# A change to a kernel

A Trainium2 kernel in Tile for eight cores. Each change is traced through the code before it is run; then its result is given, and at the end why.

## The inputs

From the reference program:

~~~python
kernel_name = 'mk_prb_d1_jaxref_r8_148c53'
~~~

The reference program's inputs, by name, type and shape, before any split over the cores:

~~~text
L0_attn_x: bfloat16 [8, 256, 256]
L0_attn_w_qkv: bfloat16 [768, 256]
L0_attn_b_qkv: bfloat16 [768]
L0_attn_w_o: bfloat16 [256, 256]
L0_attn_b_o: bfloat16 [256]
L0_ffn_gate_w: bfloat16 [64, 256]
L0_ffn_w_gate_up: bfloat16 [64, 352, 256]
L0_ffn_w_down: bfloat16 [64, 256, 176]
L0_ffn_ws_gate_up: bfloat16 [704, 256]
L0_ffn_ws_down: bfloat16 [256, 352]
~~~

## The kernel

This version passes the check below.

~~~python
import concourse.bass as bass
from concourse import mybir
from concourse.libnrt import PhysicalAddress, get_dma_mask_from_physical, logical_to_physical_core_id
BF = mybir.dt.bfloat16
F32 = mybir.dt.float32
ALU = mybir.AluOpType
AF = mybir.ActivationFunctionType
ET = mybir.EngineType
GROUPS = [list(range(8))]
C = 48
NSL = 8 * C
BIG = 3.0e38
def input_shard_spec():
    ax = ("core_a", "core_b", "hbm")
    return {
        "L0_attn_x": (ax, None, None),
    }
def kernel(tc, ins, outs):
    Kern(tc, ins, outs[0]).run()
class Kern:
    def __init__(self, tc, ins, out):
        self.tc, self.nc, self.ins, self.out = tc, tc.nc, ins, out
    def f(self):
        return self.ps.tile([128, 512], F32, name="psb", tag="b")
    plan = ""
    def bank(self):
        w, self.plan = self.plan[:1] or "t", self.plan[1:]
        return w
    def b(self):
        w = self.bank()
        if w == "a":
            return self.accf.bitcast(BF)
        if w == "s":
            return self.ps.tile([128, 1024], BF, name="psh", tag="b")
        return self.pt.tile([128, 1024], BF, name="ptb", tag="t")
    def ft(self):
        w = self.bank()
        if w == "a":
            return self.accf
        if w == "s":
            return self.f()
        return self.pt.tile([128, 512], F32, name="ptf", tag="t")
    def warm(self, n):
        for _ in range(n):
            self.nc.tensor.matmul(self.accf, self.ones[:], self.wz[:], start=True, stop=True)
    def cp(self, eng, o, i):
        if eng is self.nc.scalar:
            eng.copy(o, i)
        else:
            eng.tensor_copy(o, i)
    def tile(self, shape, dt, name):
        return self.sb.tile(shape, dt, name=name)
    def loads(self):
        nc, ins, tile = self.nc, self.ins, self.tile
        S, A = nc.sync, nc.scalar
        self.x = tile([128, 2, 256], BF, "x")
        S.dma_start(out=self.x[:], in_=ins["L0_attn_x"].rearrange("o (t p) f -> p (o t) f", p=128))
        self.gw = tile([64, 256], BF, "gw")
        S.dma_start(out=self.gw[:], in_=ins["L0_ffn_gate_w"][:, :])
        self.wqkv = tile([128, 6, 256], BF, "wqkv")
        wq = ins["L0_attn_w_qkv"].rearrange("(t p) f -> p t f", p=128)
        S.dma_start(out=self.wqkv[:], in_=wq)
        bq = ins["L0_attn_b_qkv"]
        self.bqk16 = tile([128, 4], BF, "bqk16")
        self.wgu = ins["L0_ffn_w_gate_up"].rearrange("e (u r) f -> r e u f", u=2)
        self.wd = ins["L0_ffn_w_down"].rearrange("e (p i) f -> p e i f", i=2)
        self.wguA = tile([112, 8, 2, 256], BF, "wguA")
        self.wguB = tile([128, 8, 256], BF, "wguB")
        self.wdn = tile([128, 8, 2, 176], BF, "wdn")
        S.dma_start(out=self.bqk16[:], in_=bq[0:512].rearrange("(t p) -> p t", p=128))
        base = S.partition_id() * 8
        for ep in range(4):
            self.load_pair(base, ep)
            if ep == 0:
                self.bv = tile([128, 256], BF, "bv")
                S.dma_start(out=self.bv[:], in_=bq[512:768].rearrange("(o f) -> o f", o=1).broadcast_to([128, 256]))
            if ep == 1:
                self.wo = tile([128, 2, 256], BF, "wo")
                S.dma_start(out=self.wo[:], in_=ins["L0_attn_w_o"].rearrange("(p i) f -> p i f", i=2))
        self.wsg = tile([128, 6, 256], BF, "wsg")
        wsg = ins["L0_ffn_ws_gate_up"]
        S.dma_start(out=self.wsg[:, 0:5], in_=wsg[0:640].rearrange("(t p) f -> p t f", p=128))
        S.dma_start(out=self.wsg[:, 5], in_=wsg[576:704])
        self.wsd = tile([128, 2, 352], BF, "wsd")
        S.dma_start(out=self.wsd[:], in_=ins["L0_ffn_ws_down"].rearrange("(p i) f -> p i f", i=2))
        self.bo = tile([128, 256], BF, "bo")
        S.dma_start(out=self.bo[:], in_=ins["L0_attn_b_o"].rearrange("(o f) -> o f", o=1).broadcast_to([128, 256]))
    def load_pair(self, base, ep):
        S = self.nc.sync
        e2 = slice(2 * ep, 2 * ep + 2)
        src = bass.ds(base + 2 * ep, 2)
        for u in range(2):
            S.dma_start(out=self.wguA[:, e2, u], in_=self.wgu[0:112, src, u])
        for u in range(2):
            S.dma_start(out=self.wguB[64 * u:64 * u + 64, e2], in_=self.wgu[112:176, src, u])
        S.dma_start(out=self.wdn[:, e2], in_=self.wd[:, src])
    def consts(self):
        nc, tile = self.nc, self.tile
        P, V = nc.gpsimd, nc.vector
        self.ones = tile([128, 128], BF, "ones")
        V.memset(self.ones[:], 1.0)
        self.scre = tile([128, 2], F32, "scre")
        V.memset(self.scre[:], 0.0)
        self.nc.scalar.activation(self.scre[:], self.scre[:], AF.Exp)
        self.wz = tile([128, 512], BF, "wz")
        V.memset(self.wz[:], 0.0)
        self.mhalf = tile([128, 2], F32, "mhalf")
        V.memset(self.mhalf[:], -0.5)
        self.Lx = tile([128, 2, 66], F32, "Lx")
        V.memset(self.Lx[:, :, 64:66], BIG)
        self.vaug = tile([128, 2, 16, 17], BF, "vaug")
        V.memset(self.vaug[:, :, :, 16:17], 1.0)
        self.ident = tile([128, 128], BF, "ident")
        P.affine_select(out=self.ident[:], in_=self.ones[:], compare_op=ALU.is_equal, fill=0.0, base=0,
                        pattern=[[-1, 128]], channel_multiplier=1)
        self.pidx = tile([128, 2], mybir.dt.int32, "pidx")
        P.iota(self.pidx[:], pattern=[[16, 2]], base=0, channel_multiplier=1)
        self.cvi = tile([128, 2], mybir.dt.int32, "cvi")
        P.iota(self.cvi[:], pattern=[[128, 2]], base=0, channel_multiplier=1)
        self.tri = tile([128, 128], BF, "tri")
        P.affine_select(out=self.tri[:], in_=self.ones[:], compare_op=ALU.is_gt, fill=0.0, base=0,
                        pattern=[[1, 128]], channel_multiplier=-1)
        self.iota = tile([128, 32, 8], BF, "iota")
        P.iota(self.iota[:], pattern=[[1, 32], [0, 8]], base=-64, channel_multiplier=0,
               allow_small_or_imprecise_dtypes=True)
    def consts2(self):
        nc, tile = self.nc, self.tile
        P = nc.gpsimd
        self.thr = tile([128, 3, 64], F32, "thr")
        P.memset(self.thr[:, 0:2], 32.0)
        P.memset(self.thr[:, 2], float(C))
        self.cv = tile([128, 2, 256], BF, "cv")
        P.memset(self.cv[:], -64.0)
        self.at = tile([128, 2, 16, 16], BF, "at")
        P.memset(self.at[:], 0.0)
        self.a1 = [tile([128, C, 8], BF, "a1_%d" % i) for i in range(3)]
        for a1 in self.a1:
            P.memset(a1[0:64], 0.0)
    def parity(self):
        V, tile = self.nc.vector, self.tile
        pm = tile([128, 2], mybir.dt.int32, "pmi")
        V.tensor_scalar(pm[:], self.pidx[:], 16, None, ALU.bitwise_and)
        self.par = tile([128, 2], F32, "par")
        V.tensor_scalar(self.cvi[:], self.cvi[:], 3, None, ALU.arith_shift_right)
        self.cvf = tile([128, 2], F32, "cvf")
        V.tensor_copy(self.cvf[:], self.cvi[:])
        V.tensor_scalar(self.par[:], pm[:], 1.0 / 16.0, None, ALU.mult)
    def logits(self):
        nc, tile = self.nc, self.tile
        V, A, P, T = nc.vector, nc.scalar, nc.gpsimd, nc.tensor
        p1, p2 = self.b(), self.b()
        for h in range(2):
            for t in range(2):
                T.transpose(p1[:, h * 256 + t * 128:h * 256 + t * 128 + 128], self.x[:, t, h * 128:h * 128 + 128],
                            self.ident[:])
        for h in range(2):
            T.transpose(p2[:, h * 64:h * 64 + 64], self.gw[:, h * 128:h * 128 + 128], self.ident[0:64, 0:64])
        xg = tile([128, 512], BF, "xg")
        gwT = tile([128, 2, 64], BF, "gwT")
        A.copy(xg[:], p1[:, 0:512])
        V.tensor_copy(gwT[:].rearrange("p a b -> p (a b)"), p2[:, 0:128])
        self.stats_b()
        gT = [gwT[:, h] for h in range(2)]
        self.pl = pl = self.f()
        self.pg = self.f()
        self.warm(1)
        for h in range(2):
            T.matmul(self.pg[:, 0:64], self.ones[:], gT[h], start=(h == 0), stop=(h == 1))
        for t in range(2):
            for h in range(2):
                T.matmul(pl[:, t * 64:t * 64 + 64], xg[:, h * 256 + t * 128:h * 256 + t * 128 + 128], gT[h],
                         start=(h == 0), stop=(h == 1))
    def stats(self):
        nc, tile = self.nc, self.tile
        V, P = nc.vector, nc.gpsimd
        st6 = tile([128, 2, 6], F32, "st6")
        self.mv = mv = tile([128, 2, 2], F32, "mv")
        for t in range(2):
            V.bn_stats(st6[:, t], self.x[:, t])
        for t in range(2):
            V.bn_aggr(mv[:, t], st6[:, t])
    def stats_b(self):
        nc, tile, mv = self.nc, self.tile, self.mv
        V, P = nc.vector, nc.gpsimd
        var2 = tile([128, 2], F32, "var2")
        V.tensor_scalar(var2[:], mv[:, :, 1], 1e-5, None, ALU.add)
        self.nm = nm = tile([128, 2], F32, "nm")
        V.tensor_scalar(nm[:], mv[:, :, 0], -1.0, None, ALU.mult)
        self.rstd = rstd = tile([128, 2], F32, "rstd")
        P.tensor_tensor(rstd[:], var2[:], self.mhalf[:], ALU.pow)
    def topk(self):
        nc, tile = self.nc, self.tile
        V, A, pl, nm = nc.vector, nc.scalar, self.pl, self.nm
        sg = tile([128, 64], F32, "sgs")
        V.tensor_copy(sg[:], self.pg[:, 0:64])
        v8 = tile([128, 2, 8], F32, "v8")
        for t in range(2):
            V.scalar_tensor_tensor(self.Lx[:, t, 0:64], sg[:], nm[:, t:t + 1], pl[:, t * 64:t * 64 + 64], ALU.mult, ALU.add)
        for t in range(2):
            V.max(v8[:, t], self.Lx[:, t, 0:64])
        V.memset(v8[:, :, 6:8], BIG)
        rep = tile([128, 2, 66], F32, "rep")
        for t in range(2):
            V.match_replace(rep[:, t], v8[:, t], self.Lx[:, t], -BIG)
        self.M = M = tile([128, 2, 64], BF, "M")
        V.tensor_tensor(M[:], rep[:, :, 0:64], self.Lx[:, :, 0:64], ALU.not_equal)
        Mn = self.Mn = tile([128, 64], BF, "Mn")
        V.tensor_scalar(Mn[:], M[:, 1], -1.0, None, ALU.mult)
        self.nb = nb = tile([128, 2], F32, "nb")
        V.scalar_tensor_tensor(nb[:], v8[:, :, 0], -1.0, self.rstd[:], ALU.mult, ALU.mult)
        self.xn = xn = tile([128, 2, 256], BF, "xn")
        for t in range(2):
            nc.gpsimd.tensor_scalar(xn[:, t], self.x[:, t], nm[:, t:t + 1], self.rstd[:, t:t + 1], ALU.add, ALU.mult)
    def positions(self):
        nc, tile = self.nc, self.tile
        V, T, M = nc.vector, nc.tensor, self.M
        self.pp = pp = self.f()
        T.matmul(pp[:, 0:128], self.tri[:], M[:].rearrange("p t e -> p (t e)"), start=True, stop=True)
        T.matmul(pp[:, 128:256], self.ones[:], M[:].rearrange("p t e -> p (t e)"), start=True, stop=True)
        for t in range(2):
            T.matmul(pp[:, 256:320], self.ones[:], M[:, t], start=(t == 0), stop=(t == 1))
        Mn = self.Mn
        self.posm = posm = tile([128, 2, 8, 8], BF, "posm")
        for t in range(2):
            V.scalar_tensor_tensor(posm[:, t].rearrange("p j d -> p d j"),
                                   pp[:, t * 64:t * 64 + 64].rearrange("p (d j) -> p d j", d=8),
                                   (-64.0, 33.0)[t], (M[:, 0], Mn[:])[t].rearrange("p (d j) -> p d j", d=8),
                                   ALU.add, ALU.mult)
        self.S = tile([128, 2, 8, 32, 8], BF, "S")
    def onehot(self, jp):
        js = slice(2 * jp, 2 * jp + 2)
        for t in range(2):
            self.nc.vector.tensor_tensor(self.S[:, t, js], self.posm[:, t, js].unsqueeze(2).broadcast_to([128, 2, 32, 8]),
                                         self.iota[:].unsqueeze(1).broadcast_to([128, 2, 32, 8]), ALU.is_equal)
    def overflow(self):
        V, tile = self.nc.vector, self.tile
        self.over = tile([128, 3, 64], F32, "over")
        V.tensor_tensor(self.over[:], self.pp[:, 128:320].rearrange("p (a b) -> p a b", a=3), self.thr[:], ALU.is_gt)
        self.ovft = tile([128, 1], F32, "ovft")
        self.ovf = self.ovft[:]
    def exps(self):
        A, tile = self.nc.scalar, self.tile
        self.E = tile([128, 2, 64], F32, "E")
        self.Z = tile([128, 2], F32, "Z")
        for t in range(2):
            A.activation(self.E[:, t], self.Lx[:, t, 0:64], AF.Exp, bias=self.nb[:, t:t + 1], scale=self.rstd[:, t:t + 1],
                         accum_out=self.Z[:, t:t + 1])
    def weights(self):
        V, tile = self.nc.vector, self.tile
        over = self.over
        sm = tile([128, 2], F32, "sm")
        self.EM = EM = tile([128, 2, 64], F32, "EM")
        for t in range(2):
            V.scalar_tensor_tensor(EM[:, t], self.E[:, t], 0.0, self.M[:, t], ALU.add, ALU.mult, accum_out=sm[:, t:t + 1])
        V.reduce_max(self.ovf, over[:].rearrange("p a b -> p (a b)"), axis=mybir.AxisListType.X)
        den = tile([128, 2], F32, "den")
        V.scalar_tensor_tensor(den[:], self.Z[:], 1e-20, sm[:], ALU.mult, ALU.add)
        self.rden = tile([128, 2], F32, "rden")
        ok = tile([128, 1], F32, "ok")
        V.tensor_scalar(ok[:], self.ovf, -1.0, 1.0, ALU.mult, ALU.add)
        V.reciprocal(self.rden[:], den[:])
        self.rok = tile([128, 2], F32, "rok")
        V.tensor_scalar(self.rok[:], self.rden[:], ok[:, 0:1], None, ALU.mult)
    def weights_b(self):
        V, tile, EM, rok = self.nc.vector, self.tile, self.EM, self.rok
        self.W = tile([128, 2, 8, 8], BF, "W")
        for t in range(2):
            V.tensor_scalar(self.W[:, t].rearrange("p j d -> p d j"), EM[:, t].rearrange("p (d j) -> p d j", d=8),
                            rok[:, t:t + 1], None, ALU.mult)
    def gather(self, jp, engs, units=(0, 1, 2, 3), warm=0, pool=None):
        T = self.nc.tensor
        for u in units:
            jj, h = u // 2, u % 2
            j = 2 * jp + jj
            pg = (pool or self.f)()
            if u == 0:
                self.warm(warm)
            for t in range(2):
                T.matmul(pg[:, t * 128:t * 128 + 256], self.xn[:, t, h * 128:h * 128 + 128],
                         self.S[:, t, j].rearrange("p c d -> p (c d)"), start=(t == 0), stop=(t == 1),
                         skip_group_check=True)
            self.cp(engs[u], self.xs[:, jp, :, h, jj, :].rearrange("p d c -> p c d"),
                    pg[:, 0:NSL].rearrange("p (c d) -> p c d", c=C))
    def send_x(self, jp):
        cc = self.cc
        inc = cc.remote_dma_broadcast_einops(
            self.xr[:, jp].rearrange("p r h j c -> p r (h j c)"), self.xs[:, jp].rearrange("p d h j c -> p d (h j c)"),
            remote_sem=cc.sems[jp], rearrange="R p S f -> S p R f")
        cc.wait_inc(cc.sems[jp], inc, acquire=[self.xr[:, jp]])
    def slots_by_row(self):
        T, V, S = self.nc.tensor, self.nc.vector, self.nc.sync
        p1 = self.b()
        for w, src in enumerate((self.posm, self.W)):
            T.transpose(p1[:, w * 128:w * 128 + 128], src[:].rearrange("p t j d -> p (t j d)"), self.ident[:])
        pw = self.tile([128, 2, 128], BF, "pw")
        V.tensor_copy(pw[:], p1[:, 0:256].rearrange("p (a b) -> p a b", a=2))
        scr = self.dr.tile([8, 16, 256], BF, name="scr")
        S.dma_start(out=scr[:].rearrange("d a f -> a d f"), in_=pw[:].rearrange("p w m -> p (w m)"))
        self.PW = self.tile([128, 2, 8, 2, 128], BF, "PW")
        S.dma_start(out=self.PW[:].rearrange("p t j w m -> p (t j w m)"),
                    in_=scr[:].rearrange("d a f -> d (a f)").unsqueeze(0).broadcast_to([16, 8, 4096]))
    def comb(self, j, eng=None):
        V, P = self.nc.vector, eng or self.nc.gpsimd
        ge = self.tile([128, 2, 2, 128], BF, "ge%d" % j)
        V.tensor_tensor(ge[:], self.PW[:, :, j, 0].unsqueeze(1).broadcast_to([128, 2, 2, 128]),
                        self.cv[:].rearrange("p k (t m) -> p k t m", t=2), ALU.is_equal)
        P.tensor_tensor(self.G[:, j], ge[:], self.PW[:, :, j, 1].unsqueeze(1).broadcast_to([128, 2, 2, 128]), ALU.mult)
    def acc_of(self, t):
        return (self.acc[:, t].rearrange("p a b -> p (a b)"), self.acc2)[t == 1 and self.acc2 is not None]
    acc2 = None
    def scatter(self, j, ts=(0, 1), start=False):
        T = self.nc.tensor
        for t in ts:
            for k in range(2):
                T.matmul(self.acc_of(t), self.G[:, j, k, t], self.yr[:, j, t + k],
                         start=start and k == 0, stop=(j == 7 and k == 1), skip_group_check=True)
    def qkv_w(self, part):
        T, V = self.nc.tensor, self.nc.vector
        if part == 0:
            self.wqkT = self.tile([128, 2, 512], BF, "wqkT")
            self.wvT = self.tile([128, 2, 256], BF, "wvT")
            p1 = self.b()
            for h in range(2):
                for e in range(4):
                    T.transpose(p1[:, h * 512 + e * 128:h * 512 + e * 128 + 128], self.wqkv[:, e, h * 128:h * 128 + 128],
                                self.ident[:])
            self.nc.scalar.copy(self.wqkT[:].rearrange("p a b -> p (a b)"), p1[:])
        else:
            p1 = self.b()
            for h in range(2):
                for e in range(2):
                    T.transpose(p1[:, h * 256 + e * 128:h * 256 + e * 128 + 128],
                                self.wqkv[:, 4 + e, h * 128:h * 128 + 128], self.ident[:])
            self.nc.scalar.copy(self.wvT[:].rearrange("p a b -> p (a b)"), p1[:, 0:512])
    def xn_t(self):
        T, V = self.nc.tensor, self.nc.vector
        p1 = self.b()
        for h in range(2):
            for t in range(2):
                T.transpose(p1[:, h * 256 + t * 128:h * 256 + t * 128 + 128], self.xn[:, t, h * 128:h * 128 + 128],
                            self.ident[:])
        self.xnT = self.tile([128, 2, 256], BF, "xnT")
        self.nc.scalar.copy(self.xnT[:], p1[:, 0:512].rearrange("p (a b) -> p a b", a=2))
    def qk_prep(self):
        P = self.nc.gpsimd
        self.bqk = self.tile([128, 4], F32, "bqk")
        P.tensor_copy(self.bqk[:], self.bqk16[:])
        self.bqm = self.tile([128, 2, 2], F32, "bqm")
        for par in range(2):
            P.tensor_scalar(self.bqm[:, par], self.bqk[:, 0:2], self.par[:, 1 - par:2 - par], None, ALU.mult)
        self.qT = self.tile([128, 2, 2, 256], BF, "qT")
        self.kT = self.tile([128, 2, 256], BF, "kT")
    def qk(self, g, engs):
        T, A, V = self.nc.tensor, self.nc.scalar, self.nc.vector
        pq = self.f()
        for w in range(2):
            c0 = w * 256 + g * 128
            for h in range(2):
                T.matmul(pq[:, w * 256:w * 256 + 256], self.wqkT[:, h, c0:c0 + 128], self.xnT[:, h],
                         start=(h == 0), stop=(h == 1))
        if engs[0] is A:
            A.activation(self.kT[:, g], pq[:, 256:512], AF.Identity, bias=self.bqk[:, 2 + g:3 + g])
        else:
            V.tensor_scalar(self.kT[:, g], pq[:, 256:512], self.bqk[:, 2 + g:3 + g], None, ALU.add)
        for par in range(2):
            if engs[1 + par] is A:
                A.activation(self.qT[:, par, g], pq[:, 0:256], AF.Identity, bias=self.bqm[:, par, g:g + 1],
                             scale=self.par[:, 1 - par:2 - par])
            else:
                V.tensor_scalar(self.qT[:, par, g], pq[:, 0:256], self.bqk[:, g:g + 1], self.par[:, 1 - par:2 - par],
                                ALU.add, ALU.mult)
    def vproj(self):
        T, V = self.nc.tensor, self.nc.vector
        for t in range(2):
            pv = self.f()
            for h in range(2):
                T.matmul(pv[:, 0:256], self.xnT[:, h, t * 128:t * 128 + 128], self.wvT[:, h], start=(h == 0), stop=(h == 1))
            V.tensor_tensor(self.vaug[:, t, :, 0:16], pv[:, 0:256].rearrange("p (g d) -> p g d", d=16),
                            self.bv[:].rearrange("p (g d) -> p g d", d=16), ALU.add)
    def scores(self, g, par):
        T, A = self.nc.tensor, self.nc.scalar
        if g == 0 and par == 0:
            self.probs = self.tile([128, 16, 2, 256], BF, "probs")
        sps = [self.f() for _ in range(4)]
        for k in range(2):
            for i in range(4):
                r = slice(32 * i, 32 * i + 32)
                T.matmul(sps[i][:, k * 256:k * 256 + 256], self.kT[r, g, k * 128:k * 128 + 128], self.qT[r, par, g, :],
                         start=True, stop=True)
        for i in range(4):
            A.activation(self.probs[:, 8 * g + 2 * i + par].rearrange("p k q -> p (k q)"), sps[i][:], AF.Exp, scale=0.25)
    def pv(self, g, pool=None):
        T, V = self.nc.tensor, self.nc.vector
        if g == 0:
            self.good = self.tile([128, 2, 16], mybir.dt.int32, "good")
            self.ngood = self.tile([128, 2], F32, "ngood")
        po = (pool or self.f)()
        for q in range(2):
            for i in range(8):
                c0 = q * 136 + i * 17
                for k in range(2):
                    T.matmul(po[:, c0:c0 + 17], self.probs[:, 8 * g + i, k, q * 128:q * 128 + 128],
                             self.vaug[:, k, 8 * g + i], start=(k == 0), stop=(k == 1))
        pov = po[:, 0:272].rearrange("p (q g d) -> p q g d", q=2, d=17)
        z = pov[:, :, :, 16]
        good = self.good[:, :, 8 * g:8 * g + 8]
        lo = self.wk.tile([128, 2, 8], F32, name="lo")
        V.tensor_scalar(lo[:], z, 1e-30, None, ALU.is_ge)
        V.scalar_tensor_tensor(good, z, 1e30, lo[:], ALU.is_le, ALU.mult, accum_out=self.ngood[:, g:g + 1])
        rec = self.wk.tile([128, 2, 8], F32, name="rec")
        V.reciprocal(rec[:], z)
        atr = self.wk.tile([128, 2, 8, 16], BF, name="atr")
        V.tensor_tensor(atr[:], pov[:, :, :, 0:16], rec[:].unsqueeze(3).broadcast_to([128, 2, 8, 16]), ALU.mult)
        V.copy_predicated(self.at[:, :, 8 * g:8 * g + 8], good.unsqueeze(3).broadcast_to([128, 2, 8, 16]), atr[:])
    def flag_a(self):
        V = self.nc.vector
        self.fb8 = self.tile([128, 1], BF, "flagb")
        fs = self.tile([128, 1], F32, "flags")
        V.reduce_sum(fs[:], self.ngood[:], axis=mybir.AxisListType.X)
        V.scalar_tensor_tensor(self.fb8[:], fs[:], 32.0, self.ovf, ALU.is_lt, ALU.max)
    def flag_b(self):
        V, T = self.nc.vector, self.nc.tensor
        pf = self.f()
        T.matmul(pf[:, 0:1], self.ones[:], self.fb8[:], start=True, stop=True)
        self.fi = self.tile([128, 1], mybir.dt.int32, "flagi")
        V.tensor_scalar(self.fi[:], pf[:, 0:1], 1.0, None, ALU.min)
    def flag_c(self):
        self.reg = self.nc.values_load(self.fi[0:1, 0:1], min_val=0, max_val=1)
    def fallback(self):
        tc, nc = self.tc, self.nc
        T, V, A, S = nc.tensor, nc.vector, nc.scalar, nc.sync
        wk, tile = self.fb, self.tile
        ats = tile([128, 2, 16, 16], BF, "ats")
        qs = tile([128, 2, 256], BF, "qs")
        V.tensor_tensor(qs[:], self.qT[:, 0], self.qT[:, 1], ALU.add)
        hi = tile([128, 8], mybir.dt.int32, "hi")
        nc.gpsimd.iota(hi[:], pattern=[[-16, 8]], base=0, channel_multiplier=1)
        hm = tile([128, 8], F32, "hm")
        V.tensor_scalar(hi[:], hi[:], 4, None, ALU.arith_shift_right)
        V.tensor_scalar(hm[:], hi[:], 0.0, None, ALU.is_equal)
        with tc.For_i(0, 2) as g:
            with tc.For_i(0, 8) as h:
                mc = wk.tile([128, 1], F32, name="fmc")
                V.tensor_copy(mc[:], hm[:, bass.ds(h, 1)])
                for q in range(2):
                    qh = wk.tile([128, 128], BF, name="fqh")
                    V.tensor_scalar(qh[:], qs[:, bass.ds(g, 1), q * 128:q * 128 + 128], mc[:, 0:1], None, ALU.mult)
                    ss = self.f()
                    T.matmul(ss[:, 0:256], qh[:], self.kT[:, bass.ds(g, 1), :], start=True, stop=True)
                    mx = wk.tile([128, 1], F32, name="fmx")
                    V.reduce_max(mx[:], ss[:, 0:256], axis=mybir.AxisListType.X)
                    V.tensor_scalar(mx[:], mx[:], -0.25, None, ALU.mult)
                    pr = wk.tile([128, 256], BF, name="fpr")
                    A.activation(pr[:], ss[:, 0:256], AF.Exp, scale=0.25, bias=mx[:, 0:1])
                    pp = self.b()
                    for k in range(2):
                        T.transpose(pp[:, k * 128:k * 128 + 128], pr[:, k * 128:k * 128 + 128], self.ident[:])
                    pT = wk.tile([128, 256], BF, name="fpT")
                    V.tensor_copy(pT[:], pp[:, 0:256])
                    po = self.f()
                    for k in range(2):
                        T.matmul(po[:, 0:17], pT[:, k * 128:k * 128 + 128], self.vaug[:, k, bass.ds(g * 8 + h, 1)],
                                 start=(k == 0), stop=(k == 1))
                    rc = wk.tile([128, 1], F32, name="frc")
                    V.reciprocal(rc[:], po[:, 16:17])
                    V.tensor_scalar(ats[:, q, bass.ds(g * 8 + h, 1)], po[:, 0:16], rc[:, 0:1], None, ALU.mult)
        badm = tile([128, 2, 16], mybir.dt.int32, "badm")
        V.tensor_scalar(badm[:], self.good[:], 0.0, None, ALU.is_equal)
        atz = tile([128, 2, 16, 16], BF, "atz")
        V.memset(atz[:], 0.0)
        V.copy_predicated(atz[:], badm[:].unsqueeze(3).broadcast_to([128, 2, 16, 16]), ats[:])
        atT = tile([128, 2, 256], BF, "fatT")
        p1 = self.b()
        for k in range(2):
            for q in range(2):
                T.transpose(p1[:, k * 256 + q * 128:k * 256 + q * 128 + 128],
                            atz[:, q].rearrange("p g d -> p (g d)")[:, k * 128:k * 128 + 128], self.ident[:])
        V.tensor_copy(atT[:], p1[:, 0:512].rearrange("p (a b) -> p a b", a=2))
        for t in range(2):
            py = self.f()
            for k in range(2):
                T.matmul(py[:, 0:256], atT[:, k, t * 128:t * 128 + 128], self.woT[:, k], start=(k == 0), stop=(k == 1))
            ex = self.extra[:, t].rearrange("p a b -> p (a b)")
            V.tensor_tensor(ex, ex, py[:, 0:256], ALU.add)
        Wd = tile([128, 2, 64], F32, "Wd")
        rd = tile([128, 2], F32, "rd")
        V.tensor_scalar(rd[:], self.rden[:], self.ovf, None, ALU.mult)
        for t in range(2):
            V.tensor_scalar(Wd[:, t], self.EM[:, t], rd[:, t:t + 1], None, ALU.mult)
        with tc.For_i(0, 64) as e:
            wA = wk.tile([112, 2, 256], BF, name="fwA")
            wB = wk.tile([128, 256], BF, name="fwB")
            wD = wk.tile([128, 2, 176], BF, name="fwD")
            for u in range(2):
                S.dma_start(out=wA[:, u], in_=self.wgu[0:112, bass.ds(e, 1), u])
                S.dma_start(out=wB[64 * u:64 * u + 64], in_=self.wgu[112:176, bass.ds(e, 1), u])
            S.dma_start(out=wD[:], in_=self.wd[:, bass.ds(e, 1)])
            gT = wk.tile([128, 2, 352], BF, name="fgT")
            dT = wk.tile([128, 2, 256], BF, name="fdT")
            self.w_trans(wA[:], wB[:], wD[:], gT[:].rearrange("p a b -> p (a b)"), dT[:].rearrange("p a b -> p (a b)"), V, V)
            wc = wk.tile([128, 2, 1], F32, name="fwc")
            V.tensor_copy(wc[:], Wd[:, :, bass.ds(e, 1)])
            pgs = [self.f() for _ in range(3)]
            for m in range(3):
                c0, n = 112 * m, 112 if m < 2 else 128
                for h in range(2):
                    T.matmul(pgs[m][0:n, 0:256], gT[:, h, c0:c0 + n], self.xnT[:, h], start=(h == 0), stop=(h == 1))
            s0 = wk.tile([128, 256], BF, name="fs0")
            s1 = wk.tile([128, 256], BF, name="fs1")
            a0 = wk.tile([128, 256], BF, name="fa0")
            a1 = wk.tile([128, 256], BF, name="fa1")
            A.activation(s0[0:112], pgs[0][0:112, 0:256], AF.Silu)
            A.activation(s1[64:128], pgs[2][0:64, 0:256], AF.Silu)
            V.memset(a1[0:64], 0.0)
            V.tensor_tensor(a0[0:112], s0[0:112], pgs[1][0:112, 0:256], ALU.mult)
            V.tensor_tensor(a1[64:128], s1[64:128], pgs[2][64:128, 0:256], ALU.mult)
            for t in range(2):
                py = self.f()
                T.matmul(py[:, 0:256], a0[0:112, t * 128:t * 128 + 128], dT[0:112, 0], start=True, stop=False)
                T.matmul(py[:, 0:256], a1[:, t * 128:t * 128 + 128], dT[:, 1], start=False, stop=True)
                ex = self.extra[:, t].rearrange("p a b -> p (a b)")
                V.scalar_tensor_tensor(ex, py[:, 0:256], wc[:, t, 0:1], ex, ALU.mult, ALU.add)
    def wo_t(self):
        T, V = self.nc.tensor, self.nc.vector
        self.woT = self.tile([128, 2, 256], BF, "woT")
        p1 = self.b()
        for k in range(2):
            for o in range(2):
                T.transpose(p1[:, k * 256 + o * 128:k * 256 + o * 128 + 128], self.wo[:, o, k * 128:k * 128 + 128], self.ident[:])
        V.tensor_copy(self.woT[:], p1[:, 0:512].rearrange("p (a b) -> p a b", a=2))
    def at_t(self, eng):
        T = self.nc.tensor
        self.atT = self.tile([128, 2, 256], BF, "atT")
        p1 = self.b()
        for k in range(2):
            for q in range(2):
                T.transpose(p1[:, k * 256 + q * 128:k * 256 + q * 128 + 128],
                            self.at[:, q].rearrange("p g d -> p (g d)")[:, k * 128:k * 128 + 128], self.ident[:])
        self.cp(eng, self.atT[:], p1[:, 0:512].rearrange("p (a b) -> p a b", a=2))
    def attn_b(self, k):
        T = self.nc.tensor
        for t in range(2):
            T.matmul(self.acc[:, t].rearrange("p a b -> p (a b)"), self.atT[:, k, t * 128:t * 128 + 128], self.woT[:, k],
                     start=(t == 0 and k == 0), stop=False, skip_group_check=True)
    def w_trans(self, wA, wB, wD, oG, oD, ea, eb, warm=0):
        T = self.nc.tensor
        p1 = self.b()
        self.warm(warm)
        for h in range(2):
            for u in range(2):
                T.transpose(p1[:, h * 352 + u * 112:h * 352 + u * 112 + 112], wA[:, u, h * 128:h * 128 + 128],
                            self.ident[0:112, 0:112])
            T.transpose(p1[:, h * 352 + 224:h * 352 + 352], wB[:, h * 128:h * 128 + 128], self.ident[:])
        self.cp(ea, oG, p1[:, 0:704])
        p1 = self.b()
        for k in range(2):
            for i in range(2):
                T.transpose(p1[:, k * 256 + i * 128:k * 256 + i * 128 + 128], wD[:, i, 48 * k:48 * k + 128], self.ident[:])
        self.cp(eb, oD, p1[:, 0:512])
    def exp_w(self, e, ea, eb, warm=0):
        self.w_trans(self.wguA[:, e], self.wguB[:, e], self.wdn[:, e], self.wguT[:, e].rearrange("p a b -> p (a b)"),
                     self.wdT[:, e].rearrange("p a b -> p (a b)"), ea, eb, warm)
    def shared_w(self, h, eng, eng2=None):
        T, V = self.nc.tensor, self.nc.vector
        if h == 0:
            self.wsgT = self.tile([128, 2, 704], BF, "wsgT")
            self.wsdT = self.tile([128, 3, 256], BF, "wsdT")
        p1 = self.b()
        if h < 2:
            for e in range(6):
                c0 = 128 * e if e < 5 else 576
                T.transpose(p1[:, c0:c0 + 128], self.wsg[:, e, h * 128:h * 128 + 128], self.ident[:])
            self.cp(eng, self.wsgT[:, h], p1[:, 0:704])
        else:
            for m in range(3):
                n = 128 if m < 2 else 96
                for i in range(2):
                    T.transpose(p1[0:n, m * 256 + i * 128:m * 256 + i * 128 + 128], self.wsd[:, i, m * 128:m * 128 + n],
                                self.ident[:])
            self.cp(eng, self.wsdT[:, 0:2], p1[:, 0:512].rearrange("p (a b) -> p a b", a=2))
            self.cp(eng2, self.wsdT[0:96, 2], p1[0:96, 512:768])
    def shared(self, m):
        T, V, A = self.nc.tensor, self.nc.vector, self.nc.scalar
        if m == 0:
            self.acts = self.tile([128, 3, 256], BF, "acts")
        n = 128 if m < 2 else 96
        pm = self.f()
        for u in range(2):
            for h in range(2):
                c0 = u * 352 + m * 128
                T.matmul(pm[0:n, u * 256:u * 256 + 256], self.wsgT[:, h, c0:c0 + n], self.xnT[:, h],
                         start=(h == 0), stop=(h == 1))
        sil = self.wk.tile([128, NSL], BF, name="sil")
        A.activation(sil[0:n, 0:256], pm[0:n, 0:256], AF.Silu)
        V.tensor_tensor(self.acts[0:n, m], sil[0:n, 0:256], pm[0:n, 256:512], ALU.mult)
    def shared_b(self, t):
        T, acts = self.nc.tensor, self.acts
        for m in range(3):
            n = 128 if m < 2 else 96
            T.matmul(self.acc_of(t), acts[0:n, m, t * 128:t * 128 + 128], self.wsdT[0:n, m],
                     start=False, stop=False, skip_group_check=True)
    def expert(self, j, order=(0, 2, 1)):
        T, V, A = self.nc.tensor, self.nc.vector, self.nc.scalar
        jp, jj = j // 2, j % 2
        pgs = [self.f() for _ in range(3)]
        for m in order:
            c0, n = 112 * m, 112 if m < 2 else 128
            for h in range(2):
                T.matmul(pgs[m][0:n, 0:NSL], self.wguT[:, j, h, c0:c0 + n], self.xr[:, jp, :, h, jj, :],
                         start=(h == 0), stop=(h == 1))
        wk = self.wk
        s0 = wk.tile([128, NSL], BF, name="sil")
        s1 = wk.tile([128, NSL], BF, name="sil1")
        a0 = wk.tile([128, C, 8], BF, name="a0")
        a1 = self.a1[j % 3]
        A.activation(s0[0:112], pgs[0][0:112, 0:NSL], AF.Silu)
        A.activation(s1[64:128], pgs[2][0:64, 0:NSL], AF.Silu)
        return s0, s1, a0, a1, pgs
    def act(self, st):
        V = self.nc.vector
        s0, s1, a0, a1, pgs = st
        V.tensor_tensor(a0[0:112], s0[0:112].rearrange("p (r c) -> p c r", r=8),
                        pgs[1][0:112, 0:NSL].rearrange("p (r c) -> p c r", r=8), ALU.mult)
        V.tensor_tensor(a1[64:128], s1[64:128].rearrange("p (r c) -> p c r", r=8),
                        pgs[2][64:128, 0:NSL].rearrange("p (r c) -> p c r", r=8), ALU.mult)
        return a0, a1
    def down(self, j, a, engs=None, pool=None):
        cc = self.cc
        T, V, A = self.nc.tensor, self.nc.vector, self.nc.scalar
        a0f = a[0][:].rearrange("p c r -> p (c r)")
        a1f = a[1][:].rearrange("p c r -> p (c r)")
        engs = engs or (A, V)
        for k0, n, eng in ((0, 2, engs[0]), (2, 1, engs[1])):
            py = (pool or self.f)()
            for k in range(k0, k0 + n):
                o = py[:, (k - k0) * 256:(k - k0) * 256 + 256]
                T.matmul(o, a0f[0:112, k * 128:k * 128 + 128], self.wdT[0:112, j, 0], start=True, stop=False)
                T.matmul(o, a1f[:, k * 128:k * 128 + 128], self.wdT[:, j, 1], start=False, stop=True)
            self.cp(eng, self.ys[:, j, k0:k0 + n].rearrange("p a b -> p (a b)"), py[:, 0:n * 256])
        inc = cc.remote_dma_broadcast_einops(
            self.yr[:, j].rearrange("p k h -> p (k h)"), self.ys[:, j].rearrange("p k h -> p (k h)"),
            remote_sem=cc.sems[4 + j], rearrange="R (c S) f -> S (c R) f", sizes={"c": 16})
        cc.wait_inc(cc.sems[4 + j], inc, acquire=[self.yr[:, j]])
    def slot_ids(self):
        for k in range(2):
            self.nc.gpsimd.tensor_scalar(self.cv[:, k], self.cv[:, k], self.cvf[:, k:k + 1], None, ALU.add)
    def to_rank0(self, out, dst, src, sem):
        cc = self.cc
        for arm in self.tc.SwitchCoreId([ET.Pool, ET.SP]):
            me = arm.logical % 8
            chip = [logical_to_physical_core_id(arm.logical - me + r, arm.node_id_4) for r in range(8)]
            to = PhysicalAddress.from_phys(chip[0], node_id=arm.node_id_4)
            cc.remote_dma(dst[:, me], src, remote_sem=sem, pid=to.pnc, routing_id=to.rid,
                          dma_engine_mask=get_dma_mask_from_physical(chip[me], chip[0]))
            if me == 0:
                cc.wait_inc(sem, sum(get_dma_mask_from_physical(c, chip[0]).bit_count() for c in chip), acquire=[dst])
                self.nc.sync.dma_start(out=out, in_=dst)
    def extra_init(self):
        for t in range(2):
            self.nc.gpsimd.tensor_tensor(self.extra[:, t], self.x[:, t].rearrange("p (q i) -> p i q", i=2),
                                         self.bo[:].rearrange("p (q i) -> p i q", i=2), ALU.add)
    def run(self):
        from contextlib import ExitStack
        tc, nc, tile = self.tc, self.nc, self.tile
        V, A, P, T = nc.vector, nc.scalar, nc.gpsimd, nc.tensor
        PS = bass.MemoryType.PSUM
        order = {ET.PE, ET.DVE, ET.Activation, ET.Pool}
        with ExitStack() as st:
            self.sb = st.enter_context(tc.tile_pool(name="sb", bufs=1))
            self.wk = st.enter_context(tc.tile_pool(name="wk", bufs=3))
            self.fb = st.enter_context(tc.tile_pool(name="fb", bufs=1))
            self.dr = st.enter_context(tc.tile_pool(name="dr", bufs=1, space=bass.MemoryType.DRAM))
            self.pt = st.enter_context(tc.tile_pool(name="pt", bufs=2, space=PS))
            self.xs = tile([128, 4, 8, 2, 2, C], BF, "xs")
            self.xr = tile([128, 4, 8, 2, 2, C], BF, "xr")
            self.ys = tile([128, 8, 3, 256], BF, "ys")
            self.yr = tile([128, 8, 3, 256], BF, "yr")
            fin = [tile([128, 256], BF, "fin%d" % t) for t in range(2)]
            every = [tile([128, 8, 256], BF, "every%d" % t) for t in range(2)]
            self.wguT = tile([128, 8, 2, 352], BF, "wguT")
            self.wdT = tile([128, 8, 2, 256], BF, "wdT")
            self.G = tile([128, 8, 2, 2, 128], BF, "G")
            self.extra = tile([128, 2, 2, 128], F32, "extra")
            self.cc = cc = st.enter_context(tc.collective(
                replica_groups=GROUPS, sems=14, shared_outs=[self.xr[:], self.yr[:], every[0][:], every[1][:]]))
            self.ps = st.enter_context(tc.tile_pool(name="ps", bufs=5, space=PS))
            self.pa = st.enter_context(tc.tile_pool(name="pa", bufs=1, space=PS))
            self.acc = self.pa.tile([128, 2, 2, 128], F32, name="acc")
            self.accf = self.acc[:].rearrange("p a b c -> p (a b c)")
            with tc.manual_schedule(engines=order):
                self.loads()
                self.consts()
                self.parity()
                self.stats()
                self.warm(4)
                self.logits()
                self.topk()
                self.qk_prep()
                self.qkv_w(0)
                self.warm(2)
                self.consts2()
                self.positions()
                self.xn_t()
                self.warm(1)
                self.onehot(0)
                self.onehot(1)
                self.exps()
                self.gather(0, (V, A, V, A))
                self.send_x(0)
                self.exp_w(0, V, A)
                self.overflow()
                self.gather(1, (V, A, V, A))
                self.send_x(1)
                A.activation(self.scre[:], self.scre[:], AF.Silu)
                self.exp_w(1, V, V)
                self.qk(0, (V, V, V))
                e0 = self.expert(0)
                self.onehot(2)
                a0 = self.act(e0)
                e1 = self.expert(1)
                self.qkv_w(1)
                self.qk(1, (A, A, A))
                self.exp_w(2, V, V)
                a1 = self.act(e1)
                self.down(0, a0)
                self.vproj()
                self.gather(2, (V, A, V, A))
                self.send_x(2)
                e2 = self.expert(2)
                self.onehot(3)
                a2 = self.act(e2)
                self.down(1, a1)
                self.exp_w(3, V, A)
                self.gather(3, (V, A, V, A))
                self.send_x(3)
                e3 = self.expert(3)
                self.plan = "ta" "tt" "a" "tt" "at" "ta" "t" "ta" "t" "t" "a" "t" "ta" "a" "t"
                self.weights()
                a3 = self.act(e3)
                self.down(2, a2, (V, V), self.ft)
                self.scores(0, 0)
                self.weights_b()
                self.exp_w(4, V, V)
                self.slots_by_row()
                self.scores(0, 1)
                self.exp_w(5, V, V)
                self.slot_ids()
                self.extra_init()
                self.down(3, a3, (V, V), self.ft)
                self.scores(1, 0)
                self.exp_w(6, V, V)
                self.pv(0, self.ft)
                self.scores(1, 1)
                self.exp_w(7, V, V)
                self.wo_t()
                e4 = self.expert(4, (0, 1, 2))
                self.shared_w(0, V)
                a4 = self.act(e4)
                self.shared_w(1, V)
                self.pv(1, self.ft)
                e5 = self.expert(5, (0, 1, 2))
                self.down(4, a4, None, self.ft)
                a5 = self.act(e5)
                e6 = self.expert(6, (0, 1, 2))
                self.shared_w(2, A, A)
                self.at_t(V)
                self.comb(1)
                self.comb(0, V)
                self.comb(2)
                self.down(5, a5, None, self.ft)
                self.attn_b(0)
                self.attn_b(1)
                self.comb(3)
                self.scatter(0)
                a6 = self.act(e6)
                self.comb(4, V)
                self.flag_a()
                e7 = self.expert(7, (0, 1, 2))
                self.scatter(1)
                self.comb(5)
                self.down(6, a6, None, self.ft)
                a7 = self.act(e7)
                self.comb(6)
                self.shared(0)
                self.scatter(2)
                self.comb(7)
                self.shared(1)
                self.down(7, a7, (A, V), self.ft)
                self.scatter(3)
                V.tensor_tensor(self.extra[:, 1], self.acc[:, 1], self.extra[:, 1], ALU.add)
                self.flag_b()
                self.shared(2)
                self.acc2 = self.f()[:, 0:256]
                self.scatter(4, (0,))
                self.flag_c()
            with tc.If(self.reg > 0):
                self.fallback()
            with tc.manual_schedule(engines=order):
                o = self.out.rearrange("b (t p) f -> t p b f", p=128)
                for t in range(2):
                    if t == 0:
                        for j in (5, 6, 7):
                            self.scatter(j, (0,))
                    else:
                        for j in (4, 5, 6, 7):
                            self.scatter(j, (1,), start=(j == 4))
                    self.shared_b(t)
                    a = (self.acc[:, 0], self.acc2.rearrange("p (a b) -> p a b", a=2))[t]
                    V.tensor_tensor(fin[t][:].rearrange("p (q i) -> p i q", i=2), a, self.extra[:, t], ALU.add)
                    self.to_rank0(o[t], every[t][:], fin[t][:], cc.sems[12 + t])
~~~

## The check

Each version is built for the chip and then run in the instruction-level simulator with its race detector on. The run must end, and the outputs must be finite and agree with the reference within bounds. A version can fail by a data race, a semaphore race, a deadlock, NaN or inf, wrong values, a read of memory that it has not written, or a refusal by the build. The simulator fills memory that was never written with NaN and refuses most reads of bytes that still belong to an earlier tile. Tile gives a tile its slot at its first write; tiles of one tag take their slots in the order in which the code first writes them, while other ready work may be reordered; a deadlock over slots is found when the kernel is built.

## Change 1, to the kernel above

~~~diff
--- before.py
+++ after.py
@@ -262,7 +262,7 @@
         self.rok = tile([128, 2], F32, "rok")
         V.tensor_scalar(self.rok[:], self.rden[:], ok[:, 0:1], None, ALU.mult)
     def weights_b(self):
-        V, tile, EM, rok = self.nc.vector, self.tile, self.EM, self.rok
+        V, tile, EM, rok = self.nc.gpsimd, self.tile, self.EM, self.rok
         self.W = tile([128, 2, 8, 8], BF, "W")
         for t in range(2):
             V.tensor_scalar(self.W[:, t].rearrange("p j d -> p d j"), EM[:, t].rearrange("p (d j) -> p d j", d=8),
@@ -299,12 +299,12 @@
         self.PW = self.tile([128, 2, 8, 2, 128], BF, "PW")
         S.dma_start(out=self.PW[:].rearrange("p t j w m -> p (t j w m)"),
                     in_=scr[:].rearrange("d a f -> d (a f)").unsqueeze(0).broadcast_to([16, 8, 4096]))
-    def comb(self, j, eng=None):
-        V, P = self.nc.vector, eng or self.nc.gpsimd
+    def comb(self, j, engs="VP"):
+        E, M = (dict(V=self.nc.vector, P=self.nc.gpsimd)[e] for e in engs)
         ge = self.tile([128, 2, 2, 128], BF, "ge%d" % j)
-        V.tensor_tensor(ge[:], self.PW[:, :, j, 0].unsqueeze(1).broadcast_to([128, 2, 2, 128]),
+        E.tensor_tensor(ge[:], self.PW[:, :, j, 0].unsqueeze(1).broadcast_to([128, 2, 2, 128]),
                         self.cv[:].rearrange("p k (t m) -> p k t m", t=2), ALU.is_equal)
-        P.tensor_tensor(self.G[:, j], ge[:], self.PW[:, :, j, 1].unsqueeze(1).broadcast_to([128, 2, 2, 128]), ALU.mult)
+        M.tensor_tensor(self.G[:, j], ge[:], self.PW[:, :, j, 1].unsqueeze(1).broadcast_to([128, 2, 2, 128]), ALU.mult)
     def acc_of(self, t):
         return (self.acc[:, t].rearrange("p a b -> p (a b)"), self.acc2)[t == 1 and self.acc2 is not None]
     acc2 = None
@@ -331,7 +331,7 @@
                 for e in range(2):
                     T.transpose(p1[:, h * 256 + e * 128:h * 256 + e * 128 + 128],
                                 self.wqkv[:, 4 + e, h * 128:h * 128 + 128], self.ident[:])
-            self.nc.scalar.copy(self.wvT[:].rearrange("p a b -> p (a b)"), p1[:, 0:512])
+            self.pvw = p1
     def xn_t(self):
         T, V = self.nc.tensor, self.nc.vector
         p1 = self.b()
@@ -697,13 +697,14 @@
                 self.topk()
                 self.qk_prep()
                 self.qkv_w(0)
-                self.warm(2)
+                self.plan = "a" "t"
+                self.qkv_w(1)
                 self.consts2()
                 self.positions()
                 self.xn_t()
-                self.warm(1)
                 self.onehot(0)
                 self.onehot(1)
+                A.copy(self.wvT[:].rearrange("p a b -> p (a b)"), self.pvw[:, 0:512])
                 self.exps()
                 self.gather(0, (V, A, V, A))
                 self.send_x(0)
@@ -718,7 +719,6 @@
                 self.onehot(2)
                 a0 = self.act(e0)
                 e1 = self.expert(1)
-                self.qkv_w(1)
                 self.qk(1, (A, A, A))
                 self.exp_w(2, V, V)
                 a1 = self.act(e1)
@@ -764,8 +764,8 @@
                 e6 = self.expert(6, (0, 1, 2))
                 self.shared_w(2, A, A)
                 self.at_t(V)
+                self.comb(0, "VV")
                 self.comb(1)
-                self.comb(0, V)
                 self.comb(2)
                 self.down(5, a5, None, self.ft)
                 self.attn_b(0)
@@ -773,7 +773,7 @@
                 self.comb(3)
                 self.scatter(0)
                 a6 = self.act(e6)
-                self.comb(4, V)
+                self.comb(4, "VV")
                 self.flag_a()
                 e7 = self.expert(7, (0, 1, 2))
                 self.scatter(1)
~~~

### Trace

1. The hunks in order.
 - `weights_b`: the two `tensor_scalar` writes of `W` move from vector to gpsimd. Buffers: `EM`, `rok`, `W`, all SBUF.
 - `comb`: the `eng` parameter becomes a two-letter string. Buffers: `ge%d`, `PW`, `cv`, `G`.
 - `qkv_w(1)`: the copy into `wvT` is replaced by `self.pvw = p1`.
 - `run`, early: `warm(2)` and `warm(1)` go; `self.plan = "a" "t"` is set; `qkv_w(1)` moves up; an ACT copy `pvw` to `wvT` comes before `exps`. PSUM: the `acc` bank and tag `t`.
 - `run`, middle: the old `qkv_w(1)` call goes.
 - `run`, late: `comb(0, "VV")` now precedes `comb(1)`, and `comb(4, V)` becomes `comb(4, "VV")`.

2. Is the gpsimd `W` write legal? `EM` is `tile([128, 2, 64], F32)`, `rok` is `[128, 2]` F32, and `W` is `[128, 2, 8, 8]` BF, all from the pool `sb`. No PSUM operand appears; the Trainium skill bars gpsimd from PSUM. The form, one pointer scalar `rok[:, t:t + 1]` with `None, ALU.mult`, matches what `qk_prep` already issues on gpsimd with `self.par[:, 1 - par:2 - par], None, ALU.mult`. Shapes for t=0 and t=1: the output view is p,8,8 in order d,j, and the input view is d,j with d=8. They agree. The partition step stays in dim 0.

3. Are the inputs of `W` ready? `EM` is written by vector in `weights()`, and `rok` is its last line, `V.tensor_scalar(self.rok[:], ...)`. Both are called before `weights_b()`. The crossing from vector to gpsimd is a tracked read of a tile, so a semaphore is generated. `W` is next read by `T.transpose(p1[:, w * 128:...], src[:]...)` in `slots_by_row`, now waiting on Pool instead of vector. The two Pool instructions work on the same partitions and disjoint t halves, and neither reads the other, so the warning about unsynchronised Q7 cores does not bite.

4. Can the new Pool place close a cycle? If the sends are issued on Pool, `weights_b` sits behind the send of `down(2)`. That send needs `ys[:, 2]`, copied by vector in `down(2, a2, (V, V), self.ft)`, and those copies need PE matmuls of `down(2)`. In PE order these precede `scores(0, 0)`, `exp_w(4)` and the transpose of `W`. In vector order they precede the `pw` copy, the first vector instruction that depends on `W`. Every arrow goes backward in code order. If Pool also waited there for arriving `yr`, each core's send comes before that wait and needs no `W` on any core. The next Pool work, `slot_ids` and `extra_init`, only comes later; `slot_ids` feeds `comb`. No cycle in the printed order. The engine on which `wait_inc` waits is not printed, but the argument holds for either.

5. Does `comb` still parse and pick the same engines? `E, M = (dict(...)[e] for e in engs)` yields two values from "VP" or "VV"; `self` is captured by the generator. The body uses only `E` and `M` as engines, and no old `V` or `P` remains. Default calls 1, 2, 3, 5, 6, 7 give is_equal on vector and mult on gpsimd, as before. Calls 0 and 4 pass "VV", giving vector twice, equal to the old `comb(0, V)`. No caller still passes an engine object.

6. Does the swap of `comb(0)` and `comb(1)` disturb anything? Each j has its own `ge%d` and `G[:, j]`. `scatter(0)` reads `G[:, 0]` after both calls, and `scatter(1)` follows later. Inputs `PW` and `cv` have been written by then through `slots_by_row`, `consts2` and `slot_ids`. On vector, the `G[:, 0]` mult reads `ge0` from the immediately preceding instruction; the skill warns that DRAIN alone does not protect such a read, but this is a tile dependency that Tile synchronises. That closes it.

7. Which bank does each call take? Before the new plan, `plan` is empty: `logits` and `qkv_w(0)` take `t`. After `self.plan = "a" "t"`, that is "at", `qkv_w(1)` calls `b()` once and gets "a": `self.accf.bitcast(BF)`, 512 fp32 becoming 1024 BF columns. `consts2` and `positions` take no planned bank (`positions` uses `f()`). `xn_t` calls `b()` and gets "t". The plan is empty again, so `exp_w(0)` to `exp_w(3)` take `t`. The later `self.plan = "ta" ...` assigns afresh, and the removed middle `qkv_w(1)` came before it, so no letter shifts.

8. Are the bytes of `pvw` all written and still there at the copy? The transposes write `h * 256 + e * 128` for h,e = 0,0 → 0:128; 0,1 → 128:256; 1,0 → 256:384; 1,1 → 384:512. The copy reads `self.pvw[:, 0:512]`, exactly those. Every output is contiguous with even length, so the word pairing of 2-byte transposes lands each element in place. Inputs `wqkv[:, 4 + e]` come from the whole-tile load that `qkv_w(0)` already needed, and `ident` is from `consts`.

9. Does anything write `accf` between the transposes and the copy? Writers of `acc` are `warm`, letter "a", `attn_b`, `scatter` and `shared_b`. The `warm(2)` and `warm(1)` that would have stood around the new call are both removed. `gather` has default `warm=0`, and so do `exp_w` and `w_trans`, so `warm(0)` issues nothing. The earlier `warm(4)` and the `warm(1)` in `logits` precede on PE; matmuls complete in program order by the skill. The next write is the second `ft()` of `down(2)`, letter "a" of "ta", far later, and as a write over a pending read of the same tile it waits for the ACT copy. No bank conflict follows.

10. Does the ACT order block? ACT runs the `qkv_w(0)` copy, the `xn_t` copy, the `wvT` copy, then `exps`. The `xn_t` copy waits for PE transposes of `xn`, computed by gpsimd in `topk`, which is earlier in Pool order than `consts2`. PE runs the `pvw` transposes, `positions`, `xn_t`, then `gather`. `gather(0)` copies on ACT come after `exps`. `exps` needs `nb`, `rstd` and `Lx`, ready by `topk`. Nothing points forward.

11. Is `wvT` allocated and ready before its reader? The tile is created in part 0; its first write is now the ACT copy, which writes both h halves through `p a b -> p (a b)`, 2×256 = 512. `vproj` reads it after `down(0, a0)`. `qk(1)`, which followed the old call, reads `wqkT` and `xnT`, not `wvT`.

12. Does tag `t` with 2 slots still rotate? One allocation fewer; each tile's readers are issued in its own helper, before the second following `t` tile needs the slot. Holding `pvw` in `t` could have been a concern, but it lives in `acc`, not in the tag.

13. Do stale accumulate bits matter in `acc`? `attn_b` begins with `start=(t == 0 and k == 0)`, whose clear covers the whole 2 KiB bank, so the earlier transposes leave no effect.

14. Weighing: no operand breaks a rule, no wait points forward, and no read precedes its write. The riskiest new access is the late ACT read of `pvw` in the shared `acc` bank; it is closed by the removal of `warm(2)` and `warm(1)` together with the default `warm=0` in `gather`. The forecast is that the version passes with unchanged values.

Verdict before the run: it passes the check (chance of passing: 93 in 100).

### Result

The version passed the check.

## Why change 1 passed

A near version read memory that it had not written, or went out of bounds:

~~~text
concourse.bass_interp.WorkerFailure: Worker process crashed during simulation: 2 (exit code 1), 3 (exit code 1), 4 (exit code 1), 5 (exit code 1), 6 (exit code 1), 7 (exit code 1), 8 (exit code 1)
Worker 2 raised RuntimeError: Attempt to read data for sbuf tensor G_118 (id: 16) accessed memory that's uninitialized
(The other workers' errors are in this exception's `raised`, and on stderr.)
~~~

From that version to this one:

~~~diff
--- before.py
+++ after.py
@@ -765,4 +765,6 @@
                 self.shared_w(2, A, A)
                 self.at_t(V)
+                self.comb(0, "VV")
+                self.comb(1)
                 self.comb(2)
                 self.down(5, a5, None, self.ft)
~~~

Besides the borrowed `acc` bank, the place most exposed to an unwritten read is `G`, because this change rewrites `comb` and reorders its calls. `comb(j)` alone writes `G[:, j]`, through `M.tensor_tensor(self.G[:, j], ...)`. `scatter(j)` reads `self.G[:, j, k, t]`.

In this version `self.comb(0, "VV")` and `self.comb(1)` both stand before `scatter(0)` and `scatter(1)`. The calls for j = 2 to 7 each precede their own scatter too, so all eight slices are written before they are read.

The near version lacks exactly those two calls, so slices 0 and 1 have no writer. Its message says that a read of `G_118` met uninitialized memory. The reader is not named, but only `scatter` reads `G`, and `scatter(0)` is its first call. The deciding rule comes from the check and the message: most reads of memory never written are refused, this one of `G` among them.

The borrowed bank holds as well. `positions` takes its tile from `f()`, `xn_t` takes "t", and `warm(1)` is gone, so no write to `accf` comes between the `pvw` transposes and the `A.copy` into `wvT`. The near version on a chip is not run.

The trace in hindsight. The forecast was right. Step 6 closes the read that the near version breaks ("`scatter(0)` reads `G[:, 0]` after both calls"), and steps 7 to 9 close the borrowed bank.

Step 14 overstates where it says the bank is "closed by the removal of `warm(2)` and `warm(1)`". `warm(2)` stood before the new `qkv_w(1)` call, so it would have written `accf` ahead of the transposes. Only `warm(1)`, after `xn_t`, lay between them and the copy. `gather(0)` stands after the copy, so its `warm=0` does not guard that read either.

Step 4 reasoned without the unprinted engine of `wait_inc`. By default that call executes nothing and holds no engine, so the supposed Pool wait does not exist. The pass shows no deadlock in the build or the simulator.

To carry over. When calls that fill slices of one tile are reordered or edited, list every slice's writing call and check that it precedes the call that reads that slice. When a result is parked in a shared PSUM bank, list the writes between its production and its copy.
